# A change to a kernel

A Trainium2 kernel in raw Bass. Each change is traced through the code before it is run; then its result is given, and at the end why.

## The inputs

From the reference program:

~~~python
kernel_name = 'mk_adaln_ffn_d4_seqx_r8_746b77'
~~~

The reference program's inputs, by name, type and shape:

~~~text
x: float32 [64, 32, 512]
itok_B_8_3872: int32 [64]
itok_B_1_14: int32 [64]
itok_B_0_7: int32 [64]
itok_B_9_3973: int32 [64]
L0_cond_log_dt: float32 [32]
L0_cond_C: float32 [32, 64, 2]
L0_cond_log_A_real: float32 [32, 64]
L0_cond_A_imag: float32 [32, 64]
L0_cond_D: float32 [32]
L0_ffn_weight_fp8: float8_e4m3fn [512, 512]
L0_ffn_weight_scale: float32 [1]
L1_cond_weight: float32 [16, 512, 512]
L1_ffn_w1: float32 [1376, 512]
L1_ffn_w2: float32 [1376, 512]
L1_ffn_w3: float32 [512, 1376]
L2_cond_W: float32 [512, 512]
L2_cond_Wr: float32 [8, 512]
L2_cond_A: float32 [8, 16, 512]
L2_cond_B: float32 [8, 512, 16]
L2_ffn_Wq: float32 [64, 512]
L2_ffn_Wr: float32 [48, 64]
L2_ffn_aux_keys: float32 [128, 64]
L2_ffn_aux_values: float32 [128, 512]
L2_ffn_Wvd: float32 [32, 512]
L2_ffn_Wvu: float32 [512, 32]
L2_ffn_Wu1: float32 [128, 512]
L2_ffn_bu1: float32 [128]
L2_ffn_Wu2: float32 [1, 128]
L2_ffn_bu2: float32 [1]
L2_ffn_gate_w1: float32 []
L2_ffn_gate_bias: float32 []
L2_ffn_log_rel: float32 [128]
L3_cond_conv_w: float32 [1, 1, 5]
L3_ffn_W: float32 [512, 512]
L3_ffn_b: float32 [512]
L3_ffn_A: float32 [512, 32]
L3_ffn_Bmat: float32 [32, 512]
L3_ffn_LiMEs: float32 [8, 32]
~~~

## The kernel

This version passes the check below. Parts that the changes do not touch are left out, as marked.

~~~python
import numpy as np
import concourse.bass as bass
from concourse import mybir
from contextlib import ExitStack
f32 = mybir.dt.float32
f16 = mybir.dt.float16
bf16 = mybir.dt.bfloat16
i32 = mybir.dt.int32
u8 = mybir.dt.uint8
u16 = mybir.dt.uint16
ALU = mybir.AluOpType
ACT = mybir.ActivationFunctionType
AX = mybir.AxisListType
P = 128
NB, S, D = 64, 32, 512
TOK = NB * S
DC = D // P
TB = 4
TW = TOK // TB
NT = TW // P
SEQ = TW // S
TT = TOK // P
MODES = 64
LA, LC = 16, 32
PAD = P
KROW = PAD + D
GH = 2
HG = S // GH
ADAPT = 16
GB = 4
GX = 3
GA = 3
NGR = (NB + ADAPT * (GB - 1)) // GB
HID = 1376
HCH = [min(P, HID - P * c) for c in range((HID + P - 1) // P)]
NH = len(HCH)
E, R = 8, 16
BOT, RDIM, NSLOT, VB = 64, 48, 128, 32
RANK = 32
BLK = 64
HALF = 1408
SENT = 6
CMULT = LC + LA
ANCH = TOK // 2
# ... lines 45 to 48 left out
BOUNDS = ((NF4[:-1] + NF4[1:]) * np.float32(0.5)).astype(np.float32)
STEPS = (NF4[1:] - NF4[:-1]).astype(np.float32)
STEEP = 2.0 ** 40
ROUND = float(1.5 * 2 ** 23)
# ... lines 53 to 55 left out
TWO_PI = 2 * np.pi
PI_A = float(np.float32(6.28125))
PI_B = float(np.float32(np.round((TWO_PI - 6.28125) * 2 ** 21) / 2 ** 21))
PI_C = float(np.float32(TWO_PI - 6.28125 - PI_B))
C_ID = 0
C_MUL = C_ID + P
C_IOTA = C_MUL + CMULT
C_L = C_IOTA + P
C_PCOL = C_L + DC
C_BND = C_PCOL + 1
C_NEG = C_BND + len(BOUNDS)
C_COLS = C_NEG + CMULT
# ... lines 68 to 81 left out
def build(nc, A, out):
    ctx = ExitStack()
    with ctx:
        def sb(name, shape, dt=f32):
            return ctx.enter_context(nc.sbuf_tensor(name, shape, dt))
        ps = ctx.enter_context(nc.psum_tensor("ps", [P, 8, 512], f32))
        kpad = nc.dram_tensor("kpad", [S, KROW], f32, kind="Internal")
        xkeep = nc.dram_tensor("xkeep", [P, DC, TOK], f32, kind="Internal")
        X = sb("X", [P, DC, TOK])
# ... lines 91 to 93 left out
        Y = yf.rearrange("p (c n) -> p c n", c=DC)
        uf = Up[:, :, :].rearrange("p c n -> p (c n)")
        uc = uf[:, 0:DC * TOK].rearrange("p (c n) -> p c n", c=DC)
        T = sb("T", [P, 2, GH, D])
# ... lines 98 to 100 left out
        W3T = sb("W3T", [P, NH, D])
        w1f, w2f = W1T[:, :], W2T[:, :]
        def chunk(wf, c):
            return wf[:, c * DC * P:c * DC * P + DC * HCH[c]].rearrange("p (k h) -> p k h", k=DC)
        w3f = W3T[:, :, :].rearrange("p a b -> p (a b)")
        HL, HR = 64, HCH[-1] - 64
        wl0 = (NH - 1) * DC * P
        both = [wf[:, wl0 + o * 2 * HL:wl0 + (o + 1) * 2 * HL] for wf, o in ((w1f, 0), (w1f, 1), (w1f, 2), (w2f, 0))]
        rest = w2f[:, wl0 + 2 * HL:wl0 + 2 * HL + DC * 2 * HR].rearrange("p (k m h) -> p k m h", k=DC, m=2)
# ... lines 110 to 118 left out
        NTR = LC + 2 * LA
# ... lines 120 to 126 left out
        HQ = S // 4
# ... lines 128 to 134 left out
        NS = len(strips)
# ... lines 136 to 155 left out
        NWS, WSINC = 4, [16, 16, 32, 16]
        wd = w1f[:, (NH - 5) * DC * P:(NH - 1) * DC * P]
        wb = w2f[:, (NH - 5) * DC * P:(NH - 4) * DC * P]
        WS = [[wd[:, c * D:(c + 1) * D] for c in range(DC)], [w3f[:, DC * D + c * D:DC * D + (c + 1) * D] for c in range(DC)],
              [w3f[:, 2 * DC * D + c * D:2 * DC * D + (c + 1) * D] for c in range(DC - 1)] + [wb],
              [w3f[:, c * D:(c + 1) * D] for c in range(DC)]]
        NG = 4
# ... lines 163 to 176 left out
        bm4 = rawf[:, 2048:2048 + P]
# ... lines 178 to 187 left out
        b3 = sb("b3", [P, DC])
# ... lines 189 to 199 left out
        UPS = ([(tb, c) for c in range(NH - 3) for tb in range(TB - 1)] +
# ... lines 201 to 203 left out
        LAST_REST = UPS.index((TB - 1, NH - 1))
        PLAIN = [i for i, (tb, c) in enumerate(UPS) if c < NH - 1]
        U_FIRST = [1 + max(UPS.index((tb, c)) for c in range(NH)) for tb in range(TB - 1)]
        T_FIRST = TB * NH - 2
# ... lines 208 to 221 left out
        NP, KH, OH = TB // 2, (NH - 1) // 2, DC // 2
        PRODUCTS = [(kind, o) for kind in "1263754" for o in range(OH)]
        NPROD = len(PRODUCTS)
        H = slots
# ... lines 226 to 234 left out
        BANK1 = {"1": 4, "2": 6, "6": 2, "3": 0, "7": 4, "c": 6, "5": 2, "4": 2}
# ... lines 236 to 239 left out
        MIX, MIX_N = {}, 0
# ... lines 241 to 251 left out
        X_FIRST = min(UPS.index(n) for n in kept_x)
        free = [0]
        def cut(n, parts=P):
            a = free[0]
            free[0] += n
            assert free[0] <= DC * TOK
            return uf[0:parts, a:a + n]
        def tiles(n, k, parts=P):
            return cut(n * k, parts).rearrange("p (t k) -> p t k", t=n)
# ... lines 261 to 275 left out
        PR = w1f[:, 0:TT * NSLOT].rearrange("p (t k) -> p t k", t=TT)
        PT = w1f[:, 2048:4096]
        SL, ZA, QD = SEQ, RANK, 32
        WZ = TB * QD + RANK
# ... lines 280 to 287 left out
        mx2, gm2 = w2f[:, 4928:4930], w2f[:, 4932:4934]
        gex = [w3f[:, i * TW:(i + 1) * TW] for i in range(TB // 2)]
        wT = w3f[0:64, 2048:2048 + ANCH // 2]
        ysm = w3f[:, 3072:3072 + 3 * 2 * 40].rearrange("p (a k b) -> p a k b", a=3, k=2)
        l3w = w3f[:, 3584:5632].rearrange("p (c o) -> p c o", c=DC)
        yd = [yf[:, i * TW:(i + 1) * TW] for i in range(TB // 2)]
        G = yf[:, TOK:2 * TOK]
        tmp = [yf[:, 2 * TOK + i * TW:2 * TOK + (i + 1) * TW] for i in range(2)]
        zq = yf[:, 0:TOK]
        results = [region[:, i * TW:(i + 1) * TW] for region, k in
                   ((w1f, 4), (tf, 4), (rawf, 4), (yf[:, 3 * TOK + 2 * TW:], 2), (vf, 2)) for i in range(k)]
        zg = yf[0:QD, 3 * TOK:3 * TOK + TOK // 2]
        var = sb("var", [P, TT, 2])
        lv = sb("lv", [P, TT])
        lvs = sb("lvs", [P, 2])
        lrn = sb("lrn", [P, TT])
        den = sb("den", [P, TT])
        gq = sb("gq", [P, 6, TT])
        s = {}
        for n in """l_zq g_xs a_xs d_nrm m_ready m_used g_nrm d_xs p_w16 a_rk a_v2 p_rke a_kk g_pad d_wz p_va a_va p_lgt a_lgt l_l3 a_w16 d_w16 d_ak d_rmx g_x2 l_cst l_s4 l_s5 l_w0 l_u l_x l_len l_ids l_kpz l_kp0 l_kp1 l_kp2 l_kp3 l_dsk g_dsk d_kz l_keep l_back l_strip0 l_strip1 l_strip2 l_strip3 l_strip4 l_raw0 l_raw1 l_wa0 l_wa1 l_wa2 l_wa3 l_late l_prep l_l3w l_aim g_dec g_c p_c10 d_mix a_out1 a_up g_h
                l_sml l_diag l_bm l_out d_sl
                v_step d_ones d_zp0 d_ang a_ang d_pp p_k d_k d_w0 p_conv d_conv p_ffn0 d_x1
                d_oneh p_ord d_ord p_ad ad_out  d_dq p_qt a_qt p_gu a_silu d_h p_down d_x2
                p_prep a_v1 p_v2 p_lg d_gl a_ge d_gate p_ha a_ha p_gx d_hg p_c2 a_c2 g_xc
                p_tr d_st p_q a_q p_gup a_gu p_lr a_lr p_sc d_am a_pr a_lv p_lv a_sg d_un a_gt
                d_pn p_pt a_pt p_aux d_x3 p_za a_zt d_yd d_ys a_yg d_gex p_gb a_g d_zg p_sl d_mx g_mx d_lg3 a_e3 d_th a_mk
                d_w3 p_wt a_wt p_pm d_zp p_o d_o""".split():
            s[n] = ctx.enter_context(nc.semaphore(n))
        block = ctx.enter_context(nc.Block())
        UNITS = [(1, c) for c in range(NH)] + [(3, q) for q in range(4)]
        NU = len(UNITS)
        LEV = len(BOUNDS)
        PARTS = LEV * NU
        NCV, NF0, NAD = 10, 26, 50
        UP_A, UP_B = 21, 21
        BANKS0 = [4, 5, 0, 1, 2, 3]
        BANKS_ST = [3, 2, 5, 3]
        BANKS_AUX = [6, 7, 4, 5, 2, 3, 6, 7, 4, 5, 6, 7, 4, 5, 4, 5]
        AUX_LAST = {b: n + 1 for n, b in enumerate(BANKS_AUX)}
        BANKS3 = [2, 3, 6, 7, 4, 5, 0, 1]
        QB = np.cumsum([0] + [2 if k == 1 else (NH + 3) // 4 for k, _ in UNITS]).tolist()
        K_CONV = [min(max(g - 4, 0), NCV) for g in range(HG)]
        K_FFN0 = [NCV + min(2 * (n + 1), NF0) for n in range(TB * DC)]
        AD_LAST = K_FFN0[-1] + NAD
        K_AD = [K_FFN0[-1] + (a + 1) * NAD // ADAPT for a in range(ADAPT)]
        W12 = LEV * NH
        K_UP = [AD_LAST - (-(W12 - AD_LAST) * (n + 1) // UP_A) if n < UP_A else
                min(W12 - (-(PARTS - W12) * (n + 1 - UP_A) // UP_B), PARTS) for n in range(TB * NH)]
        assert K_UP[-1] == PARTS and K_AD[-1] == AD_LAST
        W3_FIRST = NH
        def normed(eng, u):
            if u == 0:
                eng.wait_ge(s["g_nrm"], 1)
            else:
                eng.wait_ge(s["d_nrm"], u)
        QBANK = [6 + i % 2 if i < QB[2] else 4 + i % 4 for i in range(QB[NU])]
        def free_bank(i):
            return max([j + 1 for j in range(i) if QBANK[j] == QBANK[i]], default=0)
        def parts_of(K, i, first=0):
            return range(K[i - 1] if i else first, K[i])
        def units_between(a, b):
            return [u for u in range(NU) if a < LEV * (u + 1) <= b]
        def turns_ffn0(n):
            return units_between(K_FFN0[n - 3] if n >= 3 else 0, K_FFN0[n - 2]) if n >= 2 else []
        def turns_ad(a):
            return units_between(K_AD[a - 3] if a >= 3 else K_FFN0[-1], K_AD[a - 2]) if a >= 2 else []
        def turns_up(n):
            late = units_between(K_AD[-2], PARTS)
            at = {u: next(i for i in range(TB * NH) if K_UP[i] >= LEV * (u + 1)) + (1 if u >= NU - 2 else 2) for u in late}
            return [u for u in late if min(at[u], TB * NH - 1) == n]
        def unit_shape(u):
            return (HCH[UNITS[u][1]], 2 * D) if UNITS[u][0] == 1 else (P, HALF)
        def acc_of(u):
            return acc if u % 2 == 0 else tf if u >= 3 else acc_early
        def banks_before(u):
            return QB[u - 1] if u >= 2 else 0
# ... lines 364 to 390 left out
        def plain_to(n):
            return sum(i <= n for i in PLAIN)
        def product_done(eng, n):
            if plain_to(n):
                eng.wait_ge(s["g_h"], plain_to(n))
            if n + 1 - plain_to(n):
                eng.wait_ge(s["d_h"], n + 1 - plain_to(n))
        def done_step(p, kind, o):
            return NPROD * p + PRODUCTS.index((kind, o)) + 1
        def out_done(name, p, o):
            return 2 * OH * p + OH * ["M1", "C10"].index(name) + o + 1
        def tok(tb):
            return slice(tb * TW, (tb + 1) * TW)
        def tile(tb, t):
            return slice(tb * TW + t * P, tb * TW + (t + 1) * P)
        @block.sync
        def _(sp):
            halves = [slice(half * MODES, (half + 1) * MODES) for half in range(2)]
            sp.dma_start(sm[halves[0], 1, :], A["log_A_real"]).then_inc(s["l_s4"], 16)
            sp.dma_start(sm[:, 0, :], A["log_dt"].partition_broadcast(P)).then_inc(s["l_s4"], 16)
            for r in halves:
# ... lines 412 to 448 left out
            def load_x(tb):
                sp.dma_start(X[:, :, tok(tb)], A["xT"].rearrange("(c p) n -> p c n", p=P)[:, :, tok(tb)]).then_inc(s["l_x"], 16)
            load_x(0)
            kv = kpad.ap()
# ... lines 453 to 474 left out
            def keep(tb):
                sp.wait_ge(s["d_x1"], (tb + 1) * DC)
                sp.dma_start(xkeep.ap()[:, :, tok(tb)], X[:, :, tok(tb)]).then_inc(s["l_keep"], 16)
            def load_adapter(a):
                w = a % NWS
                if w == 2:
                    sp.dma_start(w3f[:, 2 * DC * D:2 * DC * D + (DC - 1) * D].rearrange("p (c o) -> p c o", c=DC - 1),
                                 A["wa"][a][0:(DC - 1) * P, :].rearrange("(c p) o -> p c o", p=P)).then_inc(s["l_wa2"], 16)
                    sp.dma_start(wb, A["wa"][a][(DC - 1) * P:, :]).then_inc(s["l_wa2"], 16)
                else:
                    dst = wd if w == 0 else w3f[:, DC * D:2 * DC * D] if w == 1 else w3f[:, 0:DC * D]
                    sp.dma_start(dst.rearrange("p (c o) -> p c o", c=DC),
                                 A["wa"][a].rearrange("(c p) o -> p c o", p=P)).then_inc(s[f"l_wa{w}"], 16)
# ... lines 488 to 521 left out
            sp.dma_start(wvu, A["wvu"]).then_inc(s["l_late"], 16)
            sp.wait_ge(s["p_down"], done_step(1, "1", OH - 1))
            sp.wait_ge(s["d_mix"], MIX["T1", 1])
            sp.wait_ge(s["l_keep"], 16 * TB)
            for tb in range(TB):
                sp.dma_start(X[:, :, tok(tb)], xkeep.ap()[:, :, tok(tb)]).then_inc(s["l_back"], 16)
            sp.wait_ge(s["p_down"], done_step(1, "5", OH - 1))
            sp.dma_start(wz[:, :, TB * QD:], A["l3a"].rearrange("(c p) o -> p c o", p=P)).then_inc(s["l_l3"], 16)
            sp.dma_start(diag, A["diag"]).then_inc(s["l_diag"], 16)
            for tb in range(TB):
                sp.dma_start(lc_i[64 * (tb % 2):64 * (tb % 2) + SEQ, tb // 2:tb // 2 + 1],
                             A["len3"][tb * SEQ:(tb + 1) * SEQ].rearrange("(n a) -> n a", a=1)).then_inc(s["l_diag"], 16)
            for oc in range(DC):
                sp.dma_start(bm4[oc * RANK:(oc + 1) * RANK, :], A["bmat"][:, oc * P:(oc + 1) * P]).then_inc(s["l_bm"], 16)
            sp.wait_ge(s["p_down"], NP * NPROD)
            sp.dma_start(l3w, A["l3w"].rearrange("(c p) o -> p c o", p=P)).then_inc(s["l_l3w"], 16)
            sp.wait_ge(s["a_zt"], TB)
            sp.wait_ge(s["d_ys"], 1)
            for oc in range(DC):
                sp.dma_start(zq[oc * RANK:(oc + 1) * RANK, :], zt[ZA:ZA + RANK, :]).then_inc(s["l_zq"], 16)
            for n in range(TB * DC):
                tb, oc = n // DC, n % DC
                sp.wait_ge(s["d_o"], n + 1)
                sp.dma_start(out[oc * P:(oc + 1) * P, tok(tb)], results[n]).then_inc(s["l_out"], 16)
            sp.wait_ge(s["l_out"], 16 * TB * DC)
        @block.gpsimd
        def _(pool):
            nc.gpsimd.memset(sm[:, 5, :], 0.0).then_inc(s["g_dsk"], 1)
            nc.gpsimd.memset(kdk, 0.0).then_inc(s["g_dsk"], 1)
            pool.dma_start(idc_i[:, :], A["ids"].rearrange("(n a) -> n a", a=1)).then_inc(s["l_ids"], 16)
            pool.dma_start(idr_i[:, :], A["ids"].partition_broadcast(NB)).then_inc(s["l_ids"], 16)
            for dst, src in ((l2r[:, :, :], A["wr"].rearrange("(c p) o -> p c o", p=P)), (rq48[:, :], A["wrq"]),
                             (akT[0:BOT, :], A["akT"]),
                             (akT[BOT:BOT + 1, :], A["log_rel"].partition_broadcast(1)),
                             (kk[BOT:BOT + 1, 0:NSLOT], A["log_rel"].partition_broadcast(1)),
                             (bu1[:, :], A["bu1"].rearrange("(n a) -> n a", a=1)), (wu2[:, :], A["wu2"]),
                             (gsc[:, 0:1], A["gate_w1"].partition_broadcast(P)),
                             (gsc[:, 1:2], A["gate_bias"].partition_broadcast(P)),
                             (gsc[:, 2:3], A["bu2"].partition_broadcast(P)),
                             (b3[:, :], A["b3"]), (b8[:, :], A["b3row"][0:E].partition_broadcast(P)),
                             (limT[:, :], A["limT"]),
                             (cw[:, :], A["conv_w"].partition_broadcast(P))):
                pool.dma_start(dst, src).then_inc(s["l_sml"], 16)
            for q in range(2):
                pool.dma_start(lim[q * 32:q * 32 + E, :], A["lim"]).then_inc(s["l_sml"], 16)
            for q in range(4):
                src = A["lang"][q]
                pool.dma_start(lan_i[q * S:(q + 1) * S, :], src.partition_broadcast(S)).then_inc(s["l_sml"], 16)
            pool.wait_ge(s["l_s5"], 64)
            pool.wait_ge(s["l_aim"], 32)
# ... lines 572 to 608 left out
            for tb in range(TB - 2):
                pool.wait_ge(s["d_mix"], MIX["C21" if tb == 0 else "C12", 0, OH - 1])
                with pool.Fori(0, TW // S // 4) as t:
                    bs = [pool.value_load(order[0:1, bass.ds(t * 4 + (tb * (TW // S) + i), 1)], min_val=0, max_val=NB - 1)
                          for i in range(4)]
                    for i, b in enumerate(bs):
                        pool.tensor_tensor(X[:, :, bass.ds(b * S, S)], X[:, :, bass.ds(b * S, S)],
                                           fo[tb][:, :, bass.ds(t * (4 * S) + i * S, S)], ALU.add
                                           ).then_inc(s["g_x2"], 1)
            pool.wait_ge(s["p_down"], done_step(1, "5", OH - 1))
            pool.wait_ge(s["a_w16"], 1)
            nc.gpsimd.tensor_copy(wzt[:, :, :, SL + E:], w16[:, :, :].unsqueeze(2).to_broadcast([P, DC, TB, E])
# ... lines 621 to 628 left out
        NSML = 16 * 20
        @block.scalar
        def _(act):
# ... lines 632 to 650 left out
            def level(m):
                u, i = divmod(m, LEV)
                h, w = unit_shape(u)
                normed(act, u)
                if m >= 2:
                    act.wait_ge(s["m_used"], m - 1)
                nc.scalar.activation(above[0:h, m % 2, 0:w], raw[0:h, u % 2, 0:w], ACT.Relu,
                                     scale=STEEP, bias=cst[0:h, C_BND + i:C_BND + i + 1]).then_inc(s["m_ready"], 1)
            def evac_quant(u):
                for m, pairs in enumerate(quant_dests(u)):
                    act.wait_ge(s["p_qt"], QB[u] + m + 1)
                    for dst, src in pairs:
                        last = nc.scalar.activation(dst, src, ACT.Copy)
                    last.then_inc(s["a_qt"], 1)
# ... lines 665 to 694 left out
            def layer1_out(p):
                for o in range(OH):
                    act.wait_ge(s["p_down"], done_step(p, "1", o))
                    if p:
                        act.wait_ge(s["d_mix"], MIX["U3", p - 1, o])
                    nc.scalar.activation(u1[o], ps[:, BANK1["1"] + o, :], ACT.Copy).then_inc(s["a_out1"], 1)
                for o in range(OH):
                    act.wait_ge(s["p_c10"], OH * p + o + 1)
                    if p:
                        act.wait_ge(s["d_mix"], MIX["T4", p])
                    nc.scalar.activation(fo[2 * p + 1][:, OH + o, :], ps[:, BANK1["c"] + o, :], ACT.Copy).then_inc(s["a_out1"], 1)
            for n, (tb, c) in enumerate(UPS):
                h = HCH[c]
# ... lines 708 to 740 left out
            def logits(tb):
                act.wait_ge(s["p_lgt"], tb + 1)
                if tb:
                    act.wait_ge(s["p_lg"], tb)
                nc.scalar.activation(lgT, ps[:, 1, 0:P], ACT.Copy).then_inc(s["a_lgt"], 1)
            def rank_in(tb):
                act.wait_ge(s["p_ha"], tb + 1)
                if tb:
                    act.wait_ge(s["d_hg"], tb)
                nc.scalar.activation(ha, ps[:, 0, :], ACT.Copy).then_inc(s["a_ha"], 1)
                act.wait_ge(s["d_gl"], tb + 1)
                nc.scalar.activation(ge, ge, ACT.Exp).then_inc(s["a_ge"], 1)
# ... lines 753 to 756 left out
            for tb in range(TB):
                def probs(t):
                    k = tb * NT + t
                    nc.scalar.activation(PR[:, k, :], am[:, t, :], ACT.Exp, bias=nmx[:, t:t + 1],
                                         accum_out=den[:, k:k + 1]).then_inc(s["a_pr"], 1)
                if tb + 1 < TB:
                    logits(tb + 1)
                act.wait_ge(s["p_c2"], tb + 1)
                nc.scalar.activation(Y[:, :, tok(tb)], ps[:, 4:8, :], ACT.Copy).then_inc(s["a_c2"], 1)
                if tb + 1 < TB:
                    rank_in(tb + 1)
# ... lines 768 to 770 left out
                nc.scalar.activation(qT[0:BOT, 0:TW // 2], ps[0:BOT, 1, 0:TW // 2], ACT.Copy)
                nc.scalar.activation(qT[0:BOT, TW // 2:], ps[BOT:, 1, 0:TW // 2], ACT.Copy).then_inc(s["a_q"], 1)
                if tb == TB - 1:
                    act.wait_ge(s["d_st"], TT + 1)
# ... lines 775 to 799 left out
            def turned(tb):
                act.wait_ge(s["p_pt"], tb + 1)
                nc.scalar.activation(PT[:, tok(tb)], ps[:, 4 + tb % 2, :], ACT.Copy).then_inc(s["a_pt"], 1)
            def slices(pair):
                act.wait_ge(s["p_za"], pair + 1)
                act.wait_ge(s["d_yd"], pair + 1)
                for j in range(2):
                    nc.scalar.activation(zt[:, tok(2 * pair + j)], ps[64 * j:64 * (j + 1), pair, :], ACT.Copy).then_inc(s["a_zt"], 1)
            for tb in range(TB):
                turned(tb)
# ... lines 810 to 814 left out
            for tb in range(TB):
                act.wait_ge(s["p_gb"], tb + 1)
                nc.scalar.activation(G[:, tok(tb)], ps[:, tb, :], ACT.Copy).then_inc(s["a_g"], 1)
            act.wait_ge(s["d_lg3"], 1)
            nc.scalar.activation(pr3, lg3, ACT.Exp).then_inc(s["a_e3"], 1)
            act.wait_ge(s["d_th"], 1)
            nc.scalar.activation(mk3, mk3, ACT.Sigmoid, scale=2.0).then_inc(s["a_mk"], 1)
            act.wait_ge(s["p_wt"], 1)
            nc.scalar.activation(wT, ps[0:64, 0, :], ACT.Copy).then_inc(s["a_wt"], 1)
        @block.tensor
        def _(pe):
            def mm(o, l, r, start, stop, **kw):
                return nc.tensor.matmul(o, l, r, start=start, stop=stop, **kw)
# ... lines 828 to 839 left out
            pe.wait_ge(s["a_w16"], 1)
            mm(ps[0:BOT, 7, 352:352 + NSLOT], wrn, rk, True, True).then_inc(s["p_rke"], 1)
            pe.wait_ge(s["d_pp"], 1)
            pe.wait_ge(s["g_dec"], S + 1)
# ... lines 844 to 852 left out
            mm(ps[0:1, 5, 0:NB], cst[0:NB, C_PCOL:C_PCOL + 1], oneh[:, 0:NB], True, True)
            mm(ps[0:1, 5, NB:NB + ADAPT + 1], ones[0:NB, 0:1], oneh[:, NB:], True, True).then_inc(s["p_ord"], 1)
            def turn_unit(u):
                kind, c = UNITS[u]
# ... lines 857 to 958 left out
            def step(p, kind, o):
# ... lines 960 to 967 left out
                elif kind == "2":
                    if p:
                        pe.wait_ge(s["a_out1"], out_done("C10", p - 1, o))
                    terms = [(A12[:, k, oc], H[lo, KH + k]) for k in range(KH)]
                    rest = (oc, lo)
                elif kind == "6":
                    if p:
                        pe.wait_ge(s["d_mix"], MIX["C21", p - 1, o])
                    pe.wait_ge(s["d_mix"], MIX["T2", p])
                    terms = [(S2[:, k, oc], T2[k]) for k in range(KH)]
                elif kind == "3":
                    pe.wait_ge(s["d_mix"], MIX["C12", p - 1, o] if p else MIX["S4"])
                    product_done(pe, max(UPS.index((hi, c)) for c in range(NH)))
                    terms = [(S4[k][:, oc], H[hi, KH + k]) for k in range(KH)]
                    rest = (oc, hi)
                elif kind == "7":
                    pe.wait_ge(s["d_mix"], MIX["C11", p, o])
                    mm(ps[:, BANK1["c"] + o, :], W3T[0:HCH[-1], NH - 1, oh], H[hi, NH - 1][0:HCH[-1], :], True, True
                       ).then_inc(s["p_c10"], 1)
                    pe.wait_ge(s["a_out1"], out_done("M1", p, o))
                    pe.wait_ge(s["d_mix"], MIX["T3", p])
                    terms = [(A21[:, k, oc], H[hi, k]) for k in range(KH)]
                elif kind == "5":
                    pe.wait_ge(s["d_mix"], MIX["U1", p, o])
                    terms = [(S1[:, k, oc], T1[k]) for k in range(KH)]
                else:
                    pe.wait_ge(s["d_mix"], MIX["C22", p, o])
                    terms = [(A22[:, k, oc], H[lo, KH + k]) for k in range(KH)]
                    rest = (oh, lo)
                b = BANK1[kind] + o
                for k, (l, r) in enumerate(terms):
                    last = mm(ps[:, b, :], l, r, k == 0, rest is None and k == KH - 1)
                if rest:
                    cols, tb = rest
                    last = mm(ps[:, b, :], W3T[0:HCH[-1], NH - 1, cols], H[tb, NH - 1][0:HCH[-1], :], False, True)
                last.then_inc(s["p_down"], 1)
            def prepare_values():
                pe.wait_ge(s["l_late"], 16 * 6)
                pe.wait_ge(s["a_out1"], out_done("C10", NP - 1, OH - 1))
                pe.wait_ge(s["d_mix"], MIX["U2", NP - 1, OH - 1])
                mm(ps[:, 7, :], v1, wvu, True, True)
                for c in range(DC):
                    last = mm(ps[:, 5, c * NSLOT:(c + 1) * NSLOT], wvu[:, c * P:(c + 1) * P], v1, True, True)
                last.then_inc(s["p_v2"], 1)
            for n in range(TB * NH):
                up(n)
                for u in turns_up(n):
                    turn_unit(u)
            pe.wait_ge(s["a_qt"], QB[NU])
            for p in range(NP):
                for kind, o in PRODUCTS:
                    step(p, kind, o)
            prepare_values()
            pe.wait_ge(s["d_x2"], X2_N)
            pe.wait_ge(s["g_x2"], NB // 2)
            def logits(tb):
                if tb >= 2:
                    pe.wait_ge(s["a_q"], tb - 1)
                for c in range(DC):
                    for t in range(NT):
                        last = mm(ps[32 * t:32 * t + E, 1, 0:P], l2r[:, c, :], X[:, c, tile(tb, t)], c == 0, c == DC - 1)
                last.then_inc(s["p_lgt"], 1)
            def rank_in(tb):
                for c in range(DC):
                    last = mm(ps[:, 0, :], l2a[:, c, :], X[:, c, tok(tb)], c == 0, c == DC - 1)
                last.then_inc(s["p_ha"], 1)
            def turn_logits(tb):
                pe.wait_ge(s["a_lgt"], tb + 1)
                nc.tensor.transpose(ps[:, 2, 0:P], lgT, ident).then_inc(s["p_lg"], 1)
            def slices(pair, part):
                if pair == 1:
                    pe.wait_ge(s["a_q"], TB)
                pe.wait_ge(s["g_xc"], 2 * pair + 2)
                for c in part:
                    for j in range(2):
                        tb = 2 * pair + j
                        mm(ps[64 * j:64 * j + QD, pair, :], wzt[:, c, tb, :], X[:, c, tok(tb)], c == 0, False)
                        mm(ps[64 * j + QD:64 * (j + 1), pair, :], wz[:, c, TB * QD:], X[:, c, tok(tb)], c == 0, False)
# ... lines 1046 to 1048 left out
            for tb in range(TB):
# ... lines 1050 to 1098 left out
                def rise():
                    for c in range(DC):
                        last = mm(ps[:, 4, :], l2u[:, c, :], Y[:, c, tok(tb)], c == 0, c == DC - 1)
                    last.then_inc(s["p_gup"], 1)
# ... lines 1103 to 1120 left out
                if tb == TB - 1:
                    rise()
                    pe.wait_ge(s["a_lv"], 1)
                    mm(ps[:, 2, 0:1], ones[:, :], lvs[:, 0:1], True, True).then_inc(s["p_lv"], 1)
                    slices(1, range(0, 1))
                pe.wait_ge(s["a_gu"], tb + 1)
# ... lines 1127 to 1130 left out
            def slices_aux(pair):
                pe.wait_ge(s["a_pt"], 2 * pair + 2)
                for j in range(2):
                    tb = 2 * pair + j
                    mm(ps[64 * j:64 * j + QD, pair, :], va[:, tb * QD:(tb + 1) * QD], PT[:, tok(tb)], False, True)
                    last = mm(ps[64 * j + QD:64 * (j + 1), pair, :], va[:, TB * QD:], PT[:, tok(tb)], False, True)
                last.then_inc(s["p_za"], 1)
            def turn_probs(tb):
                pe.wait_ge(s["d_pn"], tb + 1)
                if tb >= 2:
                    pe.wait_ge(s["a_pt"], tb - 1)
                for t in range(NT):
                    last = nc.tensor.transpose(ps[:, 4 + tb % 2, t * P:(t + 1) * P], PR[:, tb * NT + t, :], ident)
                last.then_inc(s["p_pt"], 1)
            slices(1, range(1, DC))
            def aux(n):
                tb, oc = n // DC, n % DC
                before = [k for k in range(n) if BANKS_AUX[k] == BANKS_AUX[n]]
                if before:
                    pe.wait_ge(s["d_x3"], before[-1] + 1)
                mm(ps[:, BANKS_AUX[n], :], v2[:, oc * P:(oc + 1) * P], PT[:, tok(tb)], True, True).then_inc(s["p_aux"], 1)
            def base(n):
                tb, oc = n // DC, n % DC
                if n < 2:
                    pe.wait_ge(s["a_g"], TB)
                    pe.wait_ge(s["d_x3"], AUX_LAST[BANKS3[n]])
                elif n < 6:
                    pe.wait_ge(s["d_x3"], AUX_LAST[BANKS3[n]])
                elif n < 8:
                    pe.wait_ge(s["d_zp"], 2 * (n - 5))
                else:
                    pe.wait_ge(s["d_o"], n - 7)
                for c in range(DC):
                    mm(ps[:, BANKS3[n % 8], :], l3w[:, c, oc * P:(oc + 1) * P], X[:, c, tok(tb)], c == 0, False)
            def spread_gates(pair):
                pe.wait_ge(s["d_gex"], pair + 1)
                if pair == 0:
                    pe.wait_ge(s["a_zt"], TB)
                    pe.wait_ge(s["d_yd"], 2)
                else:
                    pe.wait_ge(s["d_x3"], AUX_LAST[3])
                for j in range(2):
                    g = slice(64 * j, 64 * j + QD)
                    mm(ps[:, 2 * pair + j, :], ones[g, :], gex[pair][g, :], True, True).then_inc(s["p_gb"], 1)
            def ranks(half):
                if half == 0:
                    pe.wait_ge(s["a_wt"], 1)
                g = slice(half * 32, half * 32 + E)
                mm(ps[:, half, :], lim4[g, :], wT[g, :], True, True).then_inc(s["p_pm"], 1)
            def lift(n):
                tb, oc = n // DC, n % DC
                pe.wait_ge(s["d_zp"], tb + 1)
                g = slice(oc * RANK, (oc + 1) * RANK)
                mm(ps[:, BANKS3[n % 8], :], bm4[g, :], zq[g, tok(tb)], False, True).then_inc(s["p_o"], 1)
            for tb in range(3):
                turn_probs(tb)
            slices_aux(0)
            turn_probs(3)
            aux(0)
            slices_aux(1)
            for n in range(1, 6):
                aux(n)
            spread_gates(0)
            aux(6)
            aux(7)
            spread_gates(1)
            for n in range(8, 12):
                aux(n)
            pe.wait_ge(s["l_l3w"], 16)
# ... lines 1200 to 1209 left out
            base(3)
            pe.wait_ge(s["d_w3"], 1)
            for t in range(4):
                for q in range(2):
                    last = mm(ps[q * 32:q * 32 + E, 0, t * P:(t + 1) * P], tm3[:, 4 * q + t, :], ident, True, True)
            last.then_inc(s["p_wt"], 1)
            aux(14)
            aux(15)
# ... lines 1218 to 1229 left out
        def _(dve):
            V = nc.vector
            count = [0]
            def link(ins):
                count[0] += 1
                ins.then_inc(s["v_step"], 1)
                dve.wait_ge(s["v_step"], count[0])
            def tt(o, a, b, op):
                link(V.tensor_tensor(o, a, b, op))
            def ts(o, a, x, y, op0, op1):
                link(V.tensor_scalar(o, a, x, y, op0, op1))
            def stt(o, a, x, b, op0, op1):
                link(V.scalar_tensor_tensor(out=o, in0=a, scalar=x, in1=b, op0=op0, op1=op1))
# ... lines 1243 to 1260 left out
            def pair(i):
                return sm[:, i:i + 2, :]
            def twice(i):
                return sm[:, i:i + 1, :].to_broadcast([P, 2, S])
# ... lines 1265 to 1367 left out
            def conv_out(g):
                dve.wait_ge(s["p_conv"], g + 1)
                V.tensor_tensor(Y.rearrange("p c (b s) -> p c s b", s=S)[:, :, g * GH:(g + 1) * GH, :],
                                ps[:, g % 6, :].rearrange("p (c k b) -> p c k b", c=DC, k=GH),
                                mnat[:, :, :].unsqueeze(2).to_broadcast([P, DC, GH, NB]), ALU.mult
                                ).then_inc(s["d_conv"], 1)
# ... lines 1374 to 1412 left out
            for n in range(TB * DC):
# ... lines 1414 to 1419 left out
                V.scalar_tensor_tensor(out=X[:, oc, tok(tb)], in0=ps[:, BANKS0[n % len(BANKS0)], :], scalar=wsc[:, 0:1],
                                       in1=X[:, oc, tok(tb)], op0=ALU.mult, op1=ALU.add).then_inc(s["d_x1"], 1)
            dve.wait_ge(s["d_x1"], TB * DC)
            for i, b in enumerate(first):
# ... lines 1424 to 1430 left out
            def hidden(n):
                h = HCH[UPS[n][1]]
                dve.wait_ge(s["a_silu"], n + 1)
                tb, c = UPS[n]
                if tb % 2 == 0:
                    for j in range(2):
                        o = slice(j * HR, (j + 1) * HR)
                        V.tensor_tensor(slots[tb + j, c][HL:h, :], sg[n % 2][o, :], ps[o, 2 + n % 2, :], ALU.mult)
                V.tensor_tensor(slots[tb, c][0:HL, :], sg[n % 2][HL:2 * HL, :], ps[HL:2 * HL, n % 2, :], ALU.mult
                                ).then_inc(s["d_h"], 1)
            for n in range(TB * NH):
                if n == LAST_REST:
                    hidden(n)
                for k in parts_of(K_UP, n, AD_LAST):
                    level(k)
                if n not in PLAIN and n != LAST_REST:
                    hidden(n)
            dve.wait_ge(s["l_sml"], NSML)
            link(V.tensor_copy(lan[:, :], lan_i[:, :]))
            tt(lbias[:, :, :], cst[:, C_IOTA:C_IOTA + E].unsqueeze(1).to_broadcast([P, TT, E]),
               lan[:, :].unsqueeze(2).to_broadcast([P, TT, E]), ALU.is_equal)
            ts(lbias[:, :, :], lbias[:, :, :], 5.0, None, ALU.mult, ALU.bypass)
            ts(gsc[:, 3:4], gsc[:, 2:3], 0.5, None, ALU.mult, ALU.bypass)
            ts(gsc[:, 4:5], gsc[:, 0:1], 0.5 / 1.5, None, ALU.mult, ALU.bypass)
            stt(gsc[:, 5:6], gsc[:, 0:1], -0.5 / 1.5, gsc[:, 1:2], ALU.mult, ALU.add)
            ts(gsc[:, 5:6], gsc[:, 5:6], 0.5, None, ALU.mult, ALU.bypass)
            for q in range(2):
                g = slice(q * 32, q * 32 + E)
                link(V.tensor_copy(lim4[g, :].rearrange("p (a r) -> p a r", a=DC), lim[g, :].unsqueeze(1).to_broadcast([E, DC, RANK])))
            places = {}
            def load_places(tb):
                n = TW // S
                places[tb] = [dve.value_load(order[0:1, tb * n + i:tb * n + i + 1], min_val=0, max_val=NB - 1) for i in range(n)]
            def add_back(tb, ocs, src):
                for i, b in enumerate(places[tb]):
                    dve.tensor_tensor(X[:, ocs, bass.ds(b * S, S)], X[:, ocs, bass.ds(b * S, S)],
                                      src[:, :, i * S:(i + 1) * S], ALU.add).then_inc(s["d_x2"], 1)
            first_half, second_half = slice(0, OH), slice(OH, DC)
            def mix(o, a, b, op):
                V.tensor_tensor(o, a, b, op).then_inc(s["d_mix"], 1)
            def sums1(p):
                lo, hi = 2 * p, 2 * p + 1
                if p:
                    dve.wait_ge(s["p_down"], done_step(p - 1, "5", OH - 1))
                for k in range(KH):
                    mix(T1[k], H[hi, k], H[lo, k], ALU.subtract)
                dve.wait_ge(s["d_mix"], MIX["T1", p])
                for k in range(KH):
                    mix(T2[k], H[hi, KH + k], T1[k], ALU.subtract)
            def sums3(p):
                for k in range(KH):
                    mix(H[2 * p + 1, k], H[2 * p + 1, KH + k], H[2 * p + 1, k], ALU.subtract)
            def sums4(p):
                dve.wait_ge(s["p_down"], done_step(p, "2", OH - 1))
                dve.wait_ge(s["d_mix"], MIX["T2", p])
                for k in range(KH):
                    mix(H[2 * p, KH + k], H[2 * p, KH + k], T2[k], ALU.subtract)
            def read(kind, o):
                return ps[:, BANK1[kind] + o, :]
            def first_sums(p):
                for o in range(OH):
                    dve.wait_ge(s["a_out1"], out_done("M1", p, o))
                    dve.wait_ge(s["p_down"], done_step(p, "2", o))
                    mix(fo[2 * p][:, o, :], u1[o], read("2", o), ALU.add)
            def middle_sums(p):
                for o in range(OH):
                    dve.wait_ge(s["p_down"], done_step(p, "6", o))
                    dve.wait_ge(s["d_mix"], MIX["C11", p, o])
                    mix(u1[o], u1[o], read("6", o), ALU.add)
                load_places(TB - 2 + p)
                for o in range(OH):
                    dve.wait_ge(s["p_down"], done_step(p, "7", o))
                    dve.wait_ge(s["d_mix"], MIX["U1", p, o])
                    mix(fo[2 * p][:, OH + o, :], u1[o], read("7", o), ALU.add)
            def last_sums(p, o):
                c12, c22 = fo[2 * p + 1][:, o, :], fo[2 * p + 1][:, OH + o, :]
                dve.wait_ge(s["p_down"], done_step(p, "5", o))
                dve.wait_ge(s["a_out1"], out_done("C10", p, o))
                dve.wait_ge(s["d_mix"], MIX["U2", p, o])
                mix(c12, u1[o], read("5", o), ALU.add)
                mix(c22, c22, fo[2 * p][:, OH + o, :], ALU.add)
                dve.wait_ge(s["d_mix"], MIX["V2", p, o])
                mix(c22, c22, read("5", o), ALU.add)
                mix(c12, c12, read("3", o), ALU.add)
# ... lines 1515 to 1521 left out
            mix(S4a, A12[:, 0:KH - 2, :], S2[:, 0:KH - 2, :], ALU.subtract)
            mix(S4b, A12[:, KH - 2:, :], S2[:, KH - 2:, :], ALU.subtract)
            first_sums(0)
            sums4(0)
# ... lines 1526 to 1532 left out
            for o in range(OH):
                dve.wait_ge(s["p_down"], done_step(0, "4", o))
                mix(fo[0][:, OH + o, :], fo[0][:, OH + o, :], read("4", o), ALU.add)
            first_sums(1)
            sums4(1)
            dve.wait_ge(s["d_mix"], MIX["C11", 1, OH - 1])
            dve.wait_ge(s["l_back"], 16 * TB)
            add_back(TB - 2, first_half, fo[2][:, first_half, :])
            middle_sums(1)
            dve.wait_ge(s["d_mix"], MIX["U2", 1, OH - 1])
            add_back(TB - 2, second_half, fo[2][:, second_half, :])
            for o in range(OH):
                last_sums(1, o)
                dve.wait_ge(s["d_mix"], MIX["C12", 1, o])
                add_back(TB - 1, slice(o, DC, OH), fo[3][:, o::OH, :])
            dve.wait_ge(s["d_x2"], 2 * (NB // TB))
            for o in range(OH):
                dve.wait_ge(s["p_down"], done_step(1, "4", o))
                add_back(TB - 2, slice(OH + o, OH + o + 1), ps[:, BANK1["4"] + o:BANK1["4"] + o + 1, :])
            dve.wait_ge(s["g_x2"], NB // 2)
            dve.wait_ge(s["d_x2"], X2_N)
            for i in range(SENT):
                link(V.memset(repl[:, :, 2 + i:3 + i], -1e30 * (i + 1)))
                link(V.memset(vals[:, :, E + i:E + i + 1], -1e30 * (i + 1)))
            link(V.memset(qT[BOT:BOT + 1, :], 1.0))
            dve.wait_ge(s["p_prep"], 1)
            V.tensor_scalar(akT[0:BOT, :], akT[0:BOT, :], float(BOT ** -0.5), None, ALU.mult).then_inc(s["d_ak"], 1)
            def gates(tb):
                dve.wait_ge(s["p_lg"], tb + 1)
                tt(vals[:, :, 0:E], ps[:, 2, 0:P].rearrange("p (t e) -> p t e", t=NT)[:, :, 0:E],
                   lbias[:, tb * NT:(tb + 1) * NT, :], ALU.add)
                for t in range(NT):
                    link(V.max(top[:, t, :], vals[:, t, 0:E]))
                link(V.tensor_copy(repl[:, :, 0:2], top[:, :, 0:2]))
# ... lines 1567 to 1571 left out
                dve.wait_ge(s["a_ge"], tb + 1)
                tt(gs, gs, ge, ALU.mult)
                link(V.tensor_reduce(z4[:, 0, :], gs, AX.X, ALU.add))
                link(V.reciprocal(z4[:, 1, :], z4[:, 0, :]))
                ts(z4[:, 2, :], z4[:, 1, :], 2.0, None, ALU.mult, ALU.bypass)
                tt(gs, gs, z4[:, 2, :].unsqueeze(2).to_broadcast([P, NT, E]), ALU.mult)
                V.tensor_copy(gt.rearrange("p t (e r) -> p t e r", e=E), gs.unsqueeze(3).to_broadcast([P, NT, E, R])
                              ).then_inc(s["d_gate"], 1)
            gates(0)
            V.tensor_copy(wzt[:, :, :, 0:SL], mnat[:, :, :].rearrange("p c (t b) -> p c t b", t=TB)).then_inc(s["d_wz"], 1)
            dve.wait_ge(s["l_l3w"], 16)
            V.tensor_copy(wzt[:, :, :, SL:SL + E], l3w[:, :, 0:E].unsqueeze(2).to_broadcast([P, DC, TB, E])).then_inc(s["d_wz"], 1)
            dve.wait_ge(s["l_diag"], 16 * (TB + 1))
            link(V.memset(ysm[:, :, :, :], 0.0))
# ... lines 1586 to 1590 left out
            for tb in range(TB):
# ... lines 1592 to 1614 left out
                tt(am.rearrange("p (b t) k -> p b t k", b=2), am.rearrange("p (b t) k -> p b t k", b=2),
                   ps[:, 6:8, :].rearrange("p b (t k) -> p b t k", t=2)[:, :, :, NSLOT:], ALU.add)
                V.tensor_reduce(nmx, am, AX.X, ALU.max, negate=True).then_inc(s["d_am"], 1)
                dve.wait_ge(s["d_am"], tb + 1)
            dve.wait_ge(s["d_st"], TT + 1)
# ... lines 1620 to 1623 left out
            early, late = slice(0, TT - NT), slice(TT - NT, TT)
            def twice_den(some):
                ts(gq[:, 3, some], den[:, some], 2.0, None, ALU.mult, ALU.bypass)
                link(V.reciprocal(gq[:, 3, some], gq[:, 3, some]))
            def gated(some):
                stt(gq[:, 3, some], gq[:, 2, some], 1.0, gq[:, 3, some], ALU.add, ALU.mult)
                stt(gq[:, 4, some], gq[:, 2, some], 2 * 0.05 - 1.0, gq[:, 3, some], ALU.is_ge, ALU.mult)
            def gate_probs(tb):
                tl = slice(tb * NT, (tb + 1) * NT)
                V.tensor_tensor(PR[:, tl, :], PR[:, tl, :], gq[:, 4, tl].unsqueeze(2).to_broadcast([P, NT, NSLOT]),
                                ALU.mult).then_inc(s["d_pn"], 1)
# ... lines 1635 to 1646 left out
            gate_probs(TB - 1)
            def add_aux(some):
                for n in some:
                    tb, oc = n // DC, n % DC
                    dve.wait_ge(s["p_aux"], n + 1)
                    V.tensor_tensor(X[:, oc, tok(tb)], X[:, oc, tok(tb)], ps[:, BANKS_AUX[n], :], ALU.add
                                    ).then_inc(s["d_x3"], 1)
# ... lines 1654 to 1692 left out
            link(V.reciprocal(ss3[:, 2, :], ss3[:, 1, :]))
            tt(pr3, pr3, ss3[:, 2, :].unsqueeze(2).to_broadcast([P, 8, E]), ALU.mult)
            for t in range(8):
                link(V.max(tp3[:, t, :], pr3[:, t, :]))
            V.tensor_tensor(mk3, pr3, tp3[:, :, 1:2].to_broadcast([P, 8, E]), ALU.subtract).then_inc(s["d_th"], 1)
            dve.wait_ge(s["a_mk"], 1)
            tt(tm3, pr3, mk3, ALU.mult)
            link(V.tensor_reduce(ss3[:, 3, :], tm3, AX.X, ALU.add))
            ts(ss3[:, 3, :], ss3[:, 3, :], 1e-9, None, ALU.add, ALU.bypass)
            link(V.reciprocal(ss3[:, 4, :], ss3[:, 3, :]))
            V.tensor_tensor(tm3, tm3, ss3[:, 4, :].unsqueeze(2).to_broadcast([P, 8, E]), ALU.mult).then_inc(s["d_w3"], 1)
            add_aux(range(12, 16))
            dve.wait_ge(s["l_zq"], 16 * DC)
            for tb in range(TB):
                dve.wait_ge(s["p_pm"], tb // 2 + 1)
                zv = zq[:, tok(tb)].rearrange("p (a k) -> p a k", k=2)
                V.scalar_tensor_tensor(out=zv, in0=ps[:, tb // 2, tb % 2 * 256:tb % 2 * 256 + 256].unsqueeze(2).to_broadcast(
                    [P, 256, 2]), scalar=0.5, in1=zv, op0=ALU.mult, op1=ALU.mult).then_inc(s["d_zp"], 1)
            for n in range(TB * DC):
                tb, oc = n // DC, n % DC
                dve.wait_ge(s["p_o"], n + 1)
                tt(tmp[n % 2], ps[:, BANKS3[n % 8], :], G[:, tok(tb)], ALU.mult)
                V.scalar_tensor_tensor(out=results[n], in0=tmp[n % 2], scalar=b3[:, oc:oc + 1],
                                       in1=X[:, oc, tok(tb)], op0=ALU.add, op1=ALU.add).then_inc(s["d_o"], 1)
def kernel(**inputs):
    import numpy as _np
    import concourse.bacc as _bacc
    from concourse import mybir as _mybir
    from concourse.bass_utils import run_bass_kernel_spmd as _run
    g = {k: _np.asarray(v) for k, v in inputs.items()}
    x = g["x"]
    const, diag = constants()
    lay = {
        "const": const, "diag": diag,
        "xconv": x.transpose(2, 1, 0).reshape(DC, P, S * NB)[:, ::-1],
        "xT": x.reshape(TOK, D).T,
# ... lines 1729 to 1749 left out
    for name, a in lay.items():
        a = _np.ascontiguousarray(a)
        arrays[f"in_{name}"] = a
        A[name] = nc.dram_tensor(f"in_{name}", a.shape, _mybir.dt.from_np(a.dtype), kind="ExternalInput").ap()
    out = nc.dram_tensor("out_T", (D, TOK), f32, kind="ExternalOutput").ap()
# ... lines 1755 to 1758 left out
~~~

## The check

Each version is built for the chip and then run in the instruction-level simulator with its race detector on. The run must end, and the outputs must be finite and agree with the reference within bounds. A version can fail by a data race, a semaphore race, a deadlock, NaN or inf, wrong values, a read of memory that it has not written, or a refusal by the build. The simulator fills memory that was never written with NaN and refuses most reads of bytes that still belong to an earlier tile.

## Change 1, to the kernel above

~~~diff
--- before.py
+++ after.py
@@ -311,7 +311,7 @@
                 p_prep a_v1 p_v2 p_lg d_gl a_ge d_gate p_ha a_ha p_gx d_hg p_c2 a_c2 g_xc
                 p_tr d_st p_q a_q p_gup a_gu p_lr a_lr p_sc d_am a_pr a_lv p_lv a_sg d_un a_gt
                 d_pn p_pt a_pt p_aux d_x3 p_za a_zt d_yd d_ys a_yg d_gex p_gb a_g d_zg p_sl d_mx g_mx d_lg3 a_e3 d_th a_mk
-                d_w3 p_wt a_wt p_pm d_zp p_o d_o""".split():
+                d_w3 p_wt a_wt p_pm d_zp p_o d_o p_oh p_4h""".split():
             s[n] = ctx.enter_context(nc.semaphore(n))
         block = ctx.enter_context(nc.Block())
         UNITS = [(1, c) for c in range(NH)] + [(3, q) for q in range(4)]
@@ -323,6 +323,7 @@
         BANKS0 = [4, 5, 0, 1, 2, 3]
         BANKS_ST = [3, 2, 5, 3]
         BANKS_AUX = [6, 7, 4, 5, 2, 3, 6, 7, 4, 5, 6, 7, 4, 5, 4, 5]
+        halves = [slice(0, TW // 2), slice(TW // 2, TW)]
         AUX_LAST = {b: n + 1 for n, b in enumerate(BANKS_AUX)}
         BANKS3 = [2, 3, 6, 7, 4, 5, 0, 1]
         QB = np.cumsum([0] + [2 if k == 1 else (NH + 3) // 4 for k, _ in UNITS]).tolist()
@@ -541,9 +542,11 @@
                 sp.dma_start(zq[oc * RANK:(oc + 1) * RANK, :], zt[ZA:ZA + RANK, :]).then_inc(s["l_zq"], 16)
             for n in range(TB * DC):
                 tb, oc = n // DC, n % DC
-                sp.wait_ge(s["d_o"], n + 1)
-                sp.dma_start(out[oc * P:(oc + 1) * P, tok(tb)], results[n]).then_inc(s["l_out"], 16)
-            sp.wait_ge(s["l_out"], 16 * TB * DC)
+                for i, part in enumerate(halves if n == TB * DC - 1 else [slice(0, TW)]):
+                    sp.wait_ge(s["d_o"], n + 1 + i)
+                    sp.dma_start(out[oc * P:(oc + 1) * P, tb * TW + part.start:tb * TW + part.stop], results[n][:, part]
+                                 ).then_inc(s["l_out"], 16)
+            sp.wait_ge(s["l_out"], 16 * (TB * DC + 1))
         @block.gpsimd
         def _(pool):
             nc.gpsimd.memset(sm[:, 5, :], 0.0).then_inc(s["g_dsk"], 1)
@@ -995,11 +998,15 @@
                     terms = [(A22[:, k, oc], H[lo, KH + k]) for k in range(KH)]
                     rest = (oh, lo)
                 b = BANK1[kind] + o
-                for k, (l, r) in enumerate(terms):
-                    last = mm(ps[:, b, :], l, r, k == 0, rest is None and k == KH - 1)
-                if rest:
-                    cols, tb = rest
-                    last = mm(ps[:, b, :], W3T[0:HCH[-1], NH - 1, cols], H[tb, NH - 1][0:HCH[-1], :], False, True)
+                final = (p, kind, o) == (NP - 1, "4", OH - 1)
+                for part in [slice(0, TW // 2), slice(TW // 2, TW)] if final else [slice(0, TW)]:
+                    for k, (l, r) in enumerate(terms):
+                        last = mm(ps[:, b, part], l, r[:, part], k == 0, rest is None and k == KH - 1)
+                    if rest:
+                        cols, tb = rest
+                        last = mm(ps[:, b, part], W3T[0:HCH[-1], NH - 1, cols], H[tb, NH - 1][0:HCH[-1], part], False, True)
+                    if part.stop < TW:
+                        last.then_inc(s["p_4h"], 1)
                 last.then_inc(s["p_down"], 1)
             def prepare_values():
                 pe.wait_ge(s["l_late"], 16 * 6)
@@ -1160,6 +1167,8 @@
                     pe.wait_ge(s["d_zp"], 2 * (n - 5))
                 else:
                     pe.wait_ge(s["d_o"], n - 7)
+                if n == TB * DC - 1:
+                    return
                 for c in range(DC):
                     mm(ps[:, BANKS3[n % 8], :], l3w[:, c, oc * P:(oc + 1) * P], X[:, c, tok(tb)], c == 0, False)
             def spread_gates(pair):
@@ -1181,6 +1190,13 @@
                 tb, oc = n // DC, n % DC
                 pe.wait_ge(s["d_zp"], tb + 1)
                 g = slice(oc * RANK, (oc + 1) * RANK)
+                if n == TB * DC - 1:
+                    for part in halves:
+                        cols = slice(tb * TW + part.start, tb * TW + part.stop)
+                        for c in range(DC):
+                            mm(ps[:, BANKS3[n % 8], part], l3w[:, c, oc * P:(oc + 1) * P], X[:, c, cols], c == 0, False)
+                        mm(ps[:, BANKS3[n % 8], part], bm4[g, :], zq[g, cols], False, True).then_inc(s["p_oh"], 1)
+                    return
                 mm(ps[:, BANKS3[n % 8], :], bm4[g, :], zq[g, tok(tb)], False, True).then_inc(s["p_o"], 1)
             for tb in range(3):
                 turn_probs(tb)
@@ -1461,8 +1477,9 @@
             def load_places(tb):
                 n = TW // S
                 places[tb] = [dve.value_load(order[0:1, tb * n + i:tb * n + i + 1], min_val=0, max_val=NB - 1) for i in range(n)]
-            def add_back(tb, ocs, src):
-                for i, b in enumerate(places[tb]):
+            def add_back(tb, ocs, src, some=range(TW // S)):
+                for i in some:
+                    b = places[tb][i]
                     dve.tensor_tensor(X[:, ocs, bass.ds(b * S, S)], X[:, ocs, bass.ds(b * S, S)],
                                       src[:, :, i * S:(i + 1) * S], ALU.add).then_inc(s["d_x2"], 1)
             first_half, second_half = slice(0, OH), slice(OH, DC)
@@ -1546,9 +1563,17 @@
                 dve.wait_ge(s["d_mix"], MIX["C12", 1, o])
                 add_back(TB - 1, slice(o, DC, OH), fo[3][:, o::OH, :])
             dve.wait_ge(s["d_x2"], 2 * (NB // TB))
+            n = TW // S
             for o in range(OH):
-                dve.wait_ge(s["p_down"], done_step(1, "4", o))
-                add_back(TB - 2, slice(OH + o, OH + o + 1), ps[:, BANK1["4"] + o:BANK1["4"] + o + 1, :])
+                seqs = [slice(OH + o, OH + o + 1), ps[:, BANK1["4"] + o:BANK1["4"] + o + 1, :]]
+                if o == OH - 1:
+                    dve.wait_ge(s["p_4h"], 1)
+                    add_back(TB - 2, *seqs, range(0, n // 2))
+                    dve.wait_ge(s["p_down"], done_step(1, "4", o))
+                    add_back(TB - 2, *seqs, range(n // 2, n))
+                else:
+                    dve.wait_ge(s["p_down"], done_step(1, "4", o))
+                    add_back(TB - 2, *seqs)
             dve.wait_ge(s["g_x2"], NB // 2)
             dve.wait_ge(s["d_x2"], X2_N)
             for i in range(SENT):
@@ -1710,6 +1735,14 @@
                     [P, 256, 2]), scalar=0.5, in1=zv, op0=ALU.mult, op1=ALU.mult).then_inc(s["d_zp"], 1)
             for n in range(TB * DC):
                 tb, oc = n // DC, n % DC
+                if n == TB * DC - 1:
+                    for i, part in enumerate(halves):
+                        cols = slice(tb * TW + part.start, tb * TW + part.stop)
+                        dve.wait_ge(s["p_oh"], i + 1)
+                        tt(tmp[n % 2][:, part], ps[:, BANKS3[n % 8], part], G[:, cols], ALU.mult)
+                        V.scalar_tensor_tensor(out=results[n][:, part], in0=tmp[n % 2][:, part], scalar=b3[:, oc:oc + 1],
+                                               in1=X[:, oc, cols], op0=ALU.add, op1=ALU.add).then_inc(s["d_o"], 1)
+                    continue
                 dve.wait_ge(s["p_o"], n + 1)
                 tt(tmp[n % 2], ps[:, BANKS3[n % 8], :], G[:, tok(tb)], ALU.mult)
                 V.scalar_tensor_tensor(out=results[n], in0=tmp[n % 2], scalar=b3[:, oc:oc + 1],
~~~

### Trace

1. The hunks in order.
 - Semaphores `p_oh` and `p_4h` are added.
 - In `build`, `halves = [slice(0, TW // 2), slice(TW // 2, TW)]` is added; TW is 512, so 0:256 and 256:512.
 - Sync queue: the last output tile, n = 15, leaves in parts taken from `halves`, waiting `d_o` 16 and 17; the closing wait becomes 16 * 17 = 272.
 - PE `step`: the product (1, "4", 1) runs in two column halves, with `p_4h` after the first.
 - PE `base(15)` returns after its wait, and `lift(15)` runs base and lift per half, with `p_oh` after each.
 - DVE `add_back` takes a range of sequences, and the last product "4" is added in two groups of 8.
 - DVE final loop: n = 15 runs per half, with two `d_o` increments.

2. Semaphore counts. TB * DC is 16. Tiles 0..14 give `d_o` 1..15, and the two halves give 16 and 17. Sync waits for 16 with i = 0 and 17 with i = 1. `l_out` receives 15 * 16 + 2 * 16 = 272, the value of the closing wait. `p_oh` reaches 2, with waits 1 and 2. `p_o` stops at 15, and its largest remaining wait is n + 1 = 15 for n = 14. `base` with n = 15 waits `d_o` >= 8, which precedes the split. These counts agree.

3. `p_down` for product (1, "4", 1): one increment, after the second half, because `last.then_inc(s["p_down"], 1)` stands outside the part loop. The first half's last matmul carries `p_4h`, and the second half's is a different instruction. The total for `wait_ge(s["p_down"], NP * NPROD)` stays 2 * 14 = 28. For every other product `part` is the whole 0:512, so `part.stop < TW` is false and nothing else changes.

4. `add_back` in halves: n = 16, ranges 0..7 and 8..15. Sequence i reads `src[:, :, i * S:(i + 1) * S]`, so i = 0..7 covers columns 0:256 and i = 8..15 covers 256:512. The first group reads exactly what the first half wrote. `d_x2` still gets 16 per call pair, so `X2_N` need not change. The default call still loops over all 16.

5. Does the second half's `start` damage the first half's accumulation? The second half's k = 0 matmul has start True in the same bank. The Trainium skill, on PSUM, states that a first matmul clears written bits over the whole 2 KiB bank, not data. The first half's chain has issued its closing matmul by then, and the same page has PSUM writes landing in issue order, so no later accumulation needs its bits. The values remain. The same holds for `lift(15)`: four base matmuls and one lift for 0:256, then the same for 256:512.

6. Is bank 3 held by two engines at once? `BANK1["4"] + o` with o = 1 is 2 + 1 = 3. After `last.then_inc(s["p_4h"], 1)`, PE goes straight on to the second half. NH is 11 and KH is 5, so five terms and one rest matmul write `ps[:, 3, 256:512]`. No wait stands between the halves. On DVE, `dve.wait_ge(s["p_4h"], 1)` is followed by eight adds that read `ps[:, 3:4, 0:256]`. DVE's next wait on PE, `p_down` at `done_step(1, "4", 1)`, comes after those eight adds.

7. Thus the eight reads and six writes have no order between them. They touch disjoint columns, but one bank and all its quadrants: the outputs cover 128 partitions. The Trainium skill's page on PSUM states that a TensorE write and a VectorE read of the same bank and quadrant at once raise a collision, disjoint columns included, with wrong data to the reader. The previous code waited for `done_step(1, "4", o)` before any read of that product, so this overlap is new. It is not a rare interleaving: DVE is released by the very matmul after which PE continues.

8. Does `lift(15)` repeat it? BANKS3[15 % 8] is BANKS3[7] = 1. The first `p_oh` releases `tt(tmp[1][:, 0:256], ps[:, 1, 0:256], ...)` on DVE while PE writes `ps[:, 1, 256:512]` with five more matmuls. DVE must first finish tile 14, so the overlap depends on timing, yet nothing orders the two.

9. Bank 1 before the deferred base: `base(15)` used to write after `d_o` >= 8, which frees tile 7's read of bank 1. `lift(15)` now writes later on the same PE queue, behind that wait. `X` and `l3w` still hold their contents, because nothing printed overwrites them after `add_aux`. That closes.

10. Which `halves` does each engine read? `lift` and the final DVE loop use the one in `build`: 0:256 and 256:512. The sync function, however, already has the local line `halves = [slice(half * MODES, (half + 1) * MODES) for half in range(2)]`. MODES is 64, so inside that function the name gives 0:64 and 64:128. Unless an omitted sync line rebinds it, the last tile is stored as columns 0:64 and 64:128.

11. Consequence: `out[384:512, 1536:1664]` is written and `out[384:512, 1664:2048]`, 128 by 384 elements, has no writer. The expected semaphore total is still reached, so the run would end. With never-written memory filled with NaN, these output elements would be NaN. This is certain on every schedule, but it is seen only when outputs are examined.

12. Scratch reuse in the final loop: `tmp[1]` for n = 15 was last used by n = 13. `tt` is linked through `v_step`, and the linked `tt` of n = 14 lies between. The two halves write disjoint columns of `results[15]`, each followed by its own `d_o`. No fault here.

13. Weighing. There are two independent faults: unordered PE writes and DVE reads in bank 3 (and again in bank 1), and the shadowed `halves`, which leaves 384 output columns unwritten. The bank overlap comes in layer 1's end, well before the output store, and the check counts a PSUM bank conflict as a data race. It would be met first. If the detector judged only overlapping bytes, the NaN in the output would be the failure instead. The forecast is a failure by the bank conflict.

Verdict before the run: it fails with a data race (chance of passing: 3 in 100).

### Result

The version failed with a data race.

~~~text
PsumBankConflict: PSUM bank conflict (core 0): DVE READ(ps) and the earlier PE WRITE(ps) both use PSUM bank 3, partitions 0-31, and nothing orders them: the earlier instruction is PE instruction #1251 and engine DVE is only synchronized with PE instructions through #1245.
Prior Instruction I-6164 :  PE Matmult out=[dt.float32@ps_set+1792:[[4096, 128], [1, 256]]] in=[dt.float32@Up_set+4544:[[8576, 96], [1, 256]], dt.float32@W3T_set+5504:[[5632, 96], [1, 128]]] start_tensor_calc=False stop_tensor_calc=True tile_size=(128, 128) tile_position=(0, 0)  update:S[p_down]++1
Current Instruction I-8971 : DVE TensorTensor out=[dt.float32@X_set:R[DVE_tmp_8976][[8192, 128], [1, 32]]] in=[dt.float32@X_set:R[DVE_tmp_8976][[8192, 128], [1, 32]], dt.float32@ps_set+1536:[[4096, 128], [1, 32]]] op=AluOpType.add  update:S[d_x2]++1
~~~

## Trying a fix

Steps 6 and 7 found it: `ps_set+1792` is 3 * 512 + 256, the second half ending in `p_down`, and +1536 is the add released by `p_4h`, both in bank 3. DVE's clock reaches PE #1245, not #1251, six matmuls later. Steps 8 and 10 name bank 1 and the shadowed `halves`, also mended here.

~~~diff
--- before.py
+++ after.py
@@ -324,5 +324,5 @@
         BANKS_ST = [3, 2, 5, 3]
         BANKS_AUX = [6, 7, 4, 5, 2, 3, 6, 7, 4, 5, 6, 7, 4, 5, 4, 5]
-        halves = [slice(0, TW // 2), slice(TW // 2, TW)]
+        col_halves = [slice(0, TW // 2), slice(TW // 2, TW)]
         AUX_LAST = {b: n + 1 for n, b in enumerate(BANKS_AUX)}
         BANKS3 = [2, 3, 6, 7, 4, 5, 0, 1]
@@ -543,5 +543,5 @@
             for n in range(TB * DC):
                 tb, oc = n // DC, n % DC
-                for i, part in enumerate(halves if n == TB * DC - 1 else [slice(0, TW)]):
+                for i, part in enumerate(col_halves if n == TB * DC - 1 else [slice(0, TW)]):
                     sp.wait_ge(s["d_o"], n + 1 + i)
                     sp.dma_start(out[oc * P:(oc + 1) * P, tb * TW + part.start:tb * TW + part.stop], results[n][:, part]
@@ -1000,5 +1000,8 @@
                 b = BANK1[kind] + o
                 final = (p, kind, o) == (NP - 1, "4", OH - 1)
-                for part in [slice(0, TW // 2), slice(TW // 2, TW)] if final else [slice(0, TW)]:
+                for part in col_halves if final else [slice(0, TW)]:
+                    if part.start:
+                        pe.wait_ge(s["d_mix"], MIX["U2", p, OH - 1])
+                        b = BANK1["7"]
                     for k, (l, r) in enumerate(terms):
                         last = mm(ps[:, b, part], l, r[:, part], k == 0, rest is None and k == KH - 1)
@@ -1192,9 +1195,11 @@
                 g = slice(oc * RANK, (oc + 1) * RANK)
                 if n == TB * DC - 1:
-                    for part in halves:
+                    for i, part in enumerate(col_halves):
                         cols = slice(tb * TW + part.start, tb * TW + part.stop)
+                        pe.wait_ge(s["d_o"], n - 7 + i)
+                        bank = BANKS3[(n + i) % 8]
                         for c in range(DC):
-                            mm(ps[:, BANKS3[n % 8], part], l3w[:, c, oc * P:(oc + 1) * P], X[:, c, cols], c == 0, False)
-                        mm(ps[:, BANKS3[n % 8], part], bm4[g, :], zq[g, cols], False, True).then_inc(s["p_oh"], 1)
+                            mm(ps[:, bank, part], l3w[:, c, oc * P:(oc + 1) * P], X[:, c, cols], c == 0, False)
+                        mm(ps[:, bank, part], bm4[g, :], zq[g, cols], False, True).then_inc(s["p_oh"], 1)
                     return
                 mm(ps[:, BANKS3[n % 8], :], bm4[g, :], zq[g, tok(tb)], False, True).then_inc(s["p_o"], 1)
@@ -1571,5 +1576,5 @@
                     add_back(TB - 2, *seqs, range(0, n // 2))
                     dve.wait_ge(s["p_down"], done_step(1, "4", o))
-                    add_back(TB - 2, *seqs, range(n // 2, n))
+                    add_back(TB - 2, seqs[0], ps[:, BANK1["7"]:BANK1["7"] + 1, :], range(n // 2, n))
                 else:
                     dve.wait_ge(s["p_down"], done_step(1, "4", o))
@@ -1737,8 +1742,8 @@
                 tb, oc = n // DC, n % DC
                 if n == TB * DC - 1:
-                    for i, part in enumerate(halves):
+                    for i, part in enumerate(col_halves):
                         cols = slice(tb * TW + part.start, tb * TW + part.stop)
                         dve.wait_ge(s["p_oh"], i + 1)
-                        tt(tmp[n % 2][:, part], ps[:, BANKS3[n % 8], part], G[:, cols], ALU.mult)
+                        tt(tmp[n % 2][:, part], ps[:, BANKS3[(n + i) % 8], part], G[:, cols], ALU.mult)
                         V.scalar_tensor_tensor(out=results[n][:, part], in0=tmp[n % 2][:, part], scalar=b3[:, oc:oc + 1],
                                                in1=X[:, oc, cols], op0=ALU.add, op1=ALU.add).then_inc(s["d_o"], 1)
~~~

The halves now use banks 3 and 4, then 1 and 2. The `U2` wait frees bank 4 from product "7", and `d_o` >= 9 frees bank 2 from tile 8. Semaphore totals stay, and `col_halves` is not shadowed in the sync function, so all output columns are stored. The risk is a left-out line: `lift(8)` likely precedes `lift(15)`, otherwise the new wait would deadlock. A pass is likely. Chance of passing: 90 in 100.

The patched version passed the check.

The run confirms that the bank conflict is gone and that totals and values hold; the patched version was not run on a chip. The patch cures the fault and keeps both splits. It gives up only bank reuse: the last tile's second half also waits for tile 8. The `U2` wait likely adds no order, since PE already waits for `C22`. No run tested the bank 1 or `col_halves` hunks alone. That `lift(8)` precedes `lift(15)` was a guess, marked likely. That `U2` covers DVE's reads of product "7" rests on the left-out lines that fill `MIX`.

## Why change 1 failed

The rule is the Trainium skill's, on PSUM: a TensorE write and a VectorE read must be ordered by bank and quadrant, not by address. Before the change, the wait for `done_step(1, "4", o)` came before every read of that product, so PE had finished writing it.

A chip would be exposed too: the page reports `PSUM_COLLISION` and wrong data for colliding readers. Likely here, since PE continues at once; not run.

The trace in hindsight. Steps 6 and 7 decided it. Recounted and found to hold: 272, 28, `d_o` 16 and 17, `p_oh` 2, the 384 columns.

The result confirms that the bank conflict was met before the output store. The failing run stopped before it could show step 8's bank 1 overlap or the shadowed `halves` of steps 10 and 11. The code supports both, and the patched version has neither. Steps 9 and 10 rest on lines not all printed; step 9 says "nothing printed" and step 10 says "Unless an omitted sync line rebinds it".

To carry over. When one PSUM output is split into column parts that are released early, check that PE's next part goes to another bank or quadrant than the released engine reads, or waits for that read; disjoint columns do not separate them. Check also that a new shared name is not already local in an engine's function.
